# Gated cross-attention block with a ternary-weight, Hadamard-rotated feed-forward layer

A Trainium2 kernel in raw Bass, and a series of changes to it. Each change is traced through the code, then its result is given.

The kernel runs eight batch items, one per `b`, through layer norm, gated cross-attention with four head groups, and a feed-forward layer with quantised weights and activations. PE does the matmuls and most of the transposes, ACT the activations and many PSUM copies, DVE the elementwise steps and reductions, and Pool the masks, `pow` factors and half of two of the Hadamard stages. SP, ACT and Pool issue the DMAs. Each engine has its own straight-line program, and counted semaphores alone order them: every wait names how many increments of a producer must have arrived. Many buffers serve twice, for example `wf[1]` as `hqi` and `hqt`, and `tr2` for transposes and for the result of `down`.

## The inputs

The reference program's inputs, by name, type and shape:

~~~text
x: float32 [8, 128, 256]
ctx_2048: float32 [8, 128, 256]
L0_xattn_Wi: float32 [768, 16]
L0_xattn_bi: float32 [16]
L0_xattn_Wf: float32 [768, 16]
L0_xattn_bf: float32 [16]
L0_xattn_ln_scale: float32 [256]
L0_ffn_w_gate: float32 [1024, 256]
L0_ffn_w_up: float32 [1024, 256]
L0_ffn_w_down: float32 [256, 1024]
~~~

## The kernel

This version passes the check below. Parts that the changes do not touch are left out, as marked.

~~~python
from contextlib import ExitStack
import numpy as np
import concourse.bass as bass
from concourse import mybir
P = 128
B, S, E, NH = 8, 128, 256, 16
DH = E // NH
I = 1024
NJ = 4
HG = NH // NJ
EC = E // P
IC = I // P
VW = 32
EPS_LN, EPS_M, EPS_Q = 1e-5, 1e-6, 1e-5
QB = 128.0
MAGIC = 12582912.0
LOWEST = -3.0e38
HC = P // DH
FIRST = P + 6 * 2 * NH + 4 * NH + 2 + HC
SECOND = P + E + HG * S
ALU = mybir.AluOpType
ACT = mybir.ActivationFunctionType
AX = mybir.AxisListType
F32 = mybir.dt.float32
BF16 = mybir.dt.bfloat16
def after(eng, sem, count):
    if isinstance(count, int) and count <= 0:
        return
    eng.wait_ge(sem, count)
def build(nc, x_h, ctx_h, ctxt_h, first_h, second_h, wg_h, wu_h, wd_h, out_h, scratch):
    with ExitStack() as ctx:
        def sb(name, shape, dt=F32):
            return ctx.enter_context(nc.sbuf_tensor(name, shape, dt))
        def sem(name):
            return ctx.enter_context(nc.semaphore(name))
        bank = [ctx.enter_context(nc.psum_tensor(f"bank{i}", [P, 512], F32)) for i in range(4)]
        pair = [ctx.enter_context(nc.psum_tensor(f"pair{i}", [P, 1024], F32)) for i in range(2)]
# ... lines 38 to 52 left out
        identb = sb("identb", [P, P], BF16)
        indb = sb("indb", [12, HG * S], BF16)
        ones = sb("ones", [P, P])
        mhalf = sb("mhalf", [P, NH])
# ... lines 57 to 60 left out
        qt = sb("qt", [P, EC, B, S])
        logits = sb("logits", [P, 2, HG, B, NJ])
        gm = sb("gm", [P, 2, S])
        parts = sb("parts", [P, 3, 2, S], BF16)
        rest = sb("rest", [P, 2, 2, S])
        enm = sb("enm", [P, HG, B, NJ])
        vsum = sb("vsum", [P, B * NH])
        vaug = sb("vaug", [P, B * NH, VW])
        glhs = sb("glhs", [15, B * NJ, S], BF16)
        grhs = sb("grhs", [15, HG, B * NJ, S], BF16)
        qblk = sb("qblk", [P, 2, EC, HC, S])
        dt_ = sb("dt", [P, NJ, HG * S])
        dtiles = [dt_[:, j, :] for j in range(NJ)] + [v[:, 32 * j:32 * j + 32, :].rearrange("p h d -> p (h d)")
                                                      for j in range(NJ)]
        cmat = sb("cmat", [P, NJ, HG * S])
        hsq = sb("hsq", [P, 2, NH, DH])
        small = sb("small", [P, 2, 8, NH])
# ... lines 78 to 83 left out
        logf, fcum, mrun, mrow = (cmat[:, 3, S * n:S * n + S] for n in range(4))
        hts = sb("hts", [P, HG * S])
        stats2 = sb("stats2", [P, 2, 6])
        mv2 = sb("mv2", [P, 2, 2])
# ... lines 88 to 91 left out
        yq = sb("yq", [P, 2, E])
        xq = sb("xq", [P, B, E], BF16)
        wf = [sb(f"wf{n}", [P, 2048]) for n in range(3)]
        wneg = sb("wneg", [P, 2048], BF16)
# ... lines 96 to 100 left out
        usc = sb("usc", [P, B])
        xqt = sb("xqt", [P, B, EC, P], BF16)
        sg = wf[0].rearrange("p (u n) -> p u n", u=2)
        hqi = wf[1][:, 0:512].bitcast(BF16)
        hqt = wf[1][:, 512:1024].bitcast(BF16)
        inter = qt[:, 0, :, :].rearrange("p b s -> p (b s)")
        bf1 = cmat[:, 0:2, :].rearrange("p a n -> p (a n)")
        bf2 = cmat[:, 2:4, :].rearrange("p a n -> p (a n)")
        bf3 = v[:, 0:I // DH, :].rearrange("p h d -> p (h d)")
        it = dt_[:, 0:2, :].rearrange("p a n -> p (a n)")
        hq = dt_[:, 2:4, :].rearrange("p a n -> p (a n)")
        ftiny = sb("ftiny", [P, 2, 6])
        outb = sb("outb", [P, 2, E])
        first_in = sem("first_in")
        second_in = sem("second_in")
        ctxt_in = sem("ctxt_in")
        v_in = sem("v_in")
        pool_const = sem("pool_const")
        zero_ok = sem("zero_ok")
        identb_ok = sem("identb_ok")
        indb_ok = sem("indb_ok")
        wkv_ok = sem("wkv_ok")
        stats_ok = sem("stats_ok")
        mv_ok = sem("mv_ok")
        veps_ok = sem("veps_ok")
        rstd_ok = sem("rstd_ok")
        xn_ok = sem("xn_ok")
        qtp_ok = sem("qtp_ok")
        qt_ok = sem("qt_ok")
# ... lines 130 to 136 left out
        fln_ok = sem("fln_ok")
        gate_step = sem("gate_step")
        mrow_ok = sem("mrow_ok")
        mrowt_ok = sem("mrowt_ok")
        enm_ok = sem("enm_ok")
        parts_ok = sem("parts_ok")
        ind_in = sem("ind_in")
        parts_out = sem("parts_out")
        rows_in = sem("rows_in")
        low_in = [sem(f"low_in{k}") for k in range(2)]
        vsum_ok = sem("vsum_ok")
        vaug_ok = sem("vaug_ok")
        wabs_ok = sem("wabs_ok")
        wtot_ok = sem("wtot_ok")
        wmean_ok = sem("wmean_ok")
        wthr_ok = sem("wthr_ok")
        wneg_ok = sem("wneg_ok")
        wq_ok = sem("wq_ok")
        q_ok = sem("q_ok")
# ... lines 156 to 186 left out
        yq_ok = sem("yq_ok")
        xq_ok = sem("xq_ok")
        xqt_in = [sem(f"xqt_in{b}") for b in range(B)]
        gate_ok = sem("gate_ok")
        up_ok = sem("up_ok")
# ... lines 192 to 204 left out
        hk_ok = sem("hk_ok")
        hq_ok = sem("hq_ok")
        hqi_ok = sem("hqi_ok")
        hqtp_ok = sem("hqtp_ok")
        hqt_ok = sem("hqt_ok")
        down_ok = sem("down_ok")
        outb_ok = sem("outb_ok")
        x_in = [sem(f"x_in{n}") for n in range(2)]
        wf_in = [sem(f"wf_in{n}") for n in range(3)]
        out_done = [sem(f"out_done{u}") for u in range(2)]
        block = ctx.enter_context(nc.Block())
        qk_bank = bank[0:4]
# ... lines 217 to 219 left out
        gate2, up2 = bank[0:2], bank[2:4]
        tr2, had2 = pair[0], pair[1]
        groups = [(b, j) for b in range(B) for j in range(NJ)]
        NG = len(groups)
        def stage(eng, to, src, half, gap, done):
            s4, d4 = (t[:, 512 * half:512 * half + 512].rearrange("p (a m n) -> p m a n", m=2, n=P * gap)
                      for t in (src, to))
            for m, op in enumerate((ALU.add, ALU.subtract)):
                eng.tensor_tensor(d4[:, m, :, :], s4[:, 0, :, :], s4[:, 1, :, :], op).then_inc(done, 1)
        @block.sync
        def _(sp):
            for n in range(2):
                sp.dma_start(x[:, 4 * n:4 * n + 4, :], x_h[:, 4 * n:4 * n + 4, :]).then_inc(x_in[n], 16)
            sp.dma_start(second[:, :], second_h).then_inc(second_in, 16)
            sp.dma_start(v[:, :, :], ctx_h).then_inc(v_in, 16)
            for n, w_h in enumerate((wg_h, wu_h, wd_h)):
                sp.dma_start(wf[n][:, :], w_h).then_inc(wf_in[n], 16)
            sp.wait_ge(indb_ok, 1)
            for h in range(HG):
                sp.dma_start(grhs[0:12, h, :, :], indb[:, S * h:S * h + S].rearrange("r (o s) -> r o s", o=1)
                             .to_broadcast([12, B * NJ, S])).then_inc(ind_in, 16)
            sp.wait_ge(parts_ok, 3)
            sp.dma_start(scratch, parts[:, :, :, :]).then_inc(parts_out, 16)
            sp.wait_ge(parts_out, 16)
            sp.wait_ge(pool_const, 3)
            sp.dma_start(grhs[12:15, :, :, :].rearrange("n h g s -> n (h g) s"),
                         scratch[:, :, 1, :].rearrange("p n s -> n p s")).then_inc(rows_in, 16)
            sp.dma_start(glhs[0:4, :, :], scratch[:, 0, 0, :].rearrange("(h g) t -> h g t", h=HG)
                         ).then_inc(rows_in, 16)
            for b in range(-(B - 2), B):
                if b + B - 2 < B:
                    c = b + B - 2
                    sp.wait_ge(xq_ok, c + 1)
                    sp.dma_start_transpose(xqt[:, c, :, :], xq[:, c, :]).then_inc(xqt_in[c], 16)
                if b >= 0:
                    sp.wait_ge(outb_ok, b + 1)
                    sp.dma_start(out_h[:, b, :], outb[:, b % 2, :]).then_inc(out_done[b % 2], 16)
            for u in range(2):
                sp.wait_ge(out_done[u], 16 * B // 2)
        @block.scalar
        def _(act):
            act.dma_start(first[:, :], first_h).then_inc(first_in, 16)
            act.dma_start(ctxt[:, :, :, :], ctxt_h).then_inc(ctxt_in, 16)
            for b in range(B):
                act.wait_ge(qtp_ok, b + 1)
                nc.scalar.copy(qt[:, :, b, :], bank[4 + b % 2][:, 0:E].rearrange("p (c s) -> p c s", c=EC)
                               ).then_inc(qt_ok, 1)
            def head_blocks(b):
                after(act, qk_ok, NJ * (b - 1))
                for h in range(HC):
                    nc.scalar.activation(qblk[:, b % 2, :, h, :], qt[:, :, b, :], ACT.Copy, scale=mask[:, h:h + 1]
                                         ).then_inc(q_ok, 1)
            def abs_sum(n):
                act.wait_ge(wf_in[n], 16)
                after(act, wabs_ok, n)
                nc.scalar.activation(wneg[:, :], wf[n][:, :], ACT.Abs, accum_out=wsum[:, n:n + 1]
                                     ).then_inc(wabs_ok, 1)
            act.wait_ge(logitp_ok, 1)
            nc.scalar.copy(logit_rows, bank[0][:, :]).then_inc(logitr_ok, 1)
            abs_sum(0)
            act.wait_ge(gatep_ok, 1)
            nc.scalar.activation(fabs[:, :], bank[3][:, 0:S], ACT.Abs, bias=bias[:, 1:2]).then_inc(fabs_ok, 1)
            act.wait_ge(fabs_ok, 1)
            nc.scalar.activation(fexp[:, :], fabs[:, :], ACT.Exp, scale=-1.0).then_inc(fexp_ok, 1)
            act.wait_ge(fexp_ok, 1)
            nc.scalar.activation(fln[:, :], fexp[:, :], ACT.Ln, bias=1.0).then_inc(fln_ok, 1)
            act.wait_ge(first_in, 16)
            act.wait_ge(qt_ok, B)
            head_blocks(0)
            act.wait_ge(mrowt_ok, 1)
            nc.scalar.activation(enm[:, :, :, :].rearrange("p h b j -> p (h b j)"), bank[1][:, 0:P], ACT.Exp,
                                 scale=-1.0).then_inc(enm_ok, 1)
            abs_sum(1)
            abs_sum(2)
            head_blocks(1)
            def evacuate(b):
                act.wait_ge(pv_ok, NJ * (b + 1))
                after(act, nat_ok, b)
                nc.scalar.copy(hts[:, :], pvt[:, :]).then_inc(hts_ok, 1)
            def square(b):
                act.wait_ge(nat_ok, b + 1)
                after(act, hvar_ok, b - 1)
                nc.scalar.activation(hsq[:, b % 2, :, :], nat[:, :, 0:DH], ACT.Square).then_inc(hsq_ok, 1)
                after(act, hln_ok, b - 1)
                nc.scalar.copy(hn[:, b % 2, :, :], nat[:, :, 0:DH + 1]).then_inc(hn_ok, 1)
            def exps(b):
                if b == 1:
                    act.wait_ge(vaug_ok, 1)
                for j in range(NJ):
                    n = NJ * b + j
                    act.wait_ge(expo_ok, n + 1)
                    after(act, c_ok, n - 2 * NJ + 1)
                    nc.scalar.activation(dtiles[n % (2 * NJ)], expo_bank[n % 2][:, :], ACT.Exp).then_inc(exp_ok, 1)
            exps(0)
            for b in range(B + 1):
                if b >= 1:
                    square(b - 1)
                if b + 1 < B:
                    exps(b + 1)
                if b == 0:
                    evacuate(b)
                if b + 2 < B:
                    head_blocks(b + 2)
                if 0 < b < B:
                    evacuate(b)
            def silu(b):
                act.wait_ge(gate_ok, b + 1)
                after(act, inter_ok, b - 1)
                for hf in range(2):
                    nc.scalar.activation(sg[:, b % 2, 512 * hf:512 * hf + 512], gate2[hf][:, :], ACT.Silu,
                                         scale=gsc[:, b:b + 1]).then_inc(silu_ok, 1)
            def channels(b, half):
                act.wait_ge(itp_ok, 2 * b + 1 + half)
                after(act, had_ok, b)
                nc.scalar.copy(it[:, 512 * half:512 * half + 512], tr2[:, 512 * half:512 * half + 512]
                               ).then_inc(it_ok, 1)
            for i in range(-3, B + 1):
                if 0 <= i - 1:
                    act.wait_ge(hqtp_ok, i)
                    after(act, down_ok, i - 1)
                    nc.scalar.copy(hqt[:, :], tr2.bitcast(BF16)[:, 0:I]).then_inc(hqt_ok, 1)
                if i + 3 < B:
                    silu(i + 3)
                if 0 <= i < B:
                    act.wait_ge(hk_ok, i + 1)
                    after(act, hqi_ok, i)
                    nc.scalar.activation(hq[:, :], had2[:, :], ACT.Copy, bias=MAGIC, scale=ftiny[:, i % 2, 3:4]
                                         ).then_inc(hq_ok, 1)
                if 0 <= i + 1 < B:
                    channels(i + 1, 0)
                    channels(i + 1, 1)
        @block.gpsimd
        def _(pool):
            nc.gpsimd.memset(ones[:, :], 1.0).then_inc(pool_const, 1)
            nc.gpsimd.memset(mhalf[:, :], -0.5).then_inc(pool_const, 1)
            for n in range(2):
                sl = slice(4 * n, 4 * n + 4)
                pool.wait_ge(mv_ok, 4 * n + 4)
                nc.gpsimd.tensor_scalar(veps[:, sl], mv[:, sl, 1], EPS_LN, 1.0, ALU.add, ALU.mult
                                        ).then_inc(veps_ok, 1)
                pool.wait_ge(veps_ok, n + 1)
                pool.wait_ge(pool_const, 2)
                nc.gpsimd.tensor_tensor(rstd[:, sl], veps[:, sl], mhalf[:, 0:4], ALU.pow).then_inc(rstd_ok, 1)
            nc.gpsimd.memset(glhs[:, :, :], 1.0).then_inc(pool_const, 1)
            nc.gpsimd.memset(vaug[:, :, DH:VW], 0.0).then_inc(zero_ok, 1)
            pool.wait_ge(zero_ok, 1)
            nc.gpsimd.memset(vaug[:, :, DH:DH + 1], 1.0).then_inc(pool_const, 1)
            pool.wait_ge(vsum_ok, 2)
            nc.gpsimd.tensor_tensor(vaug[:, :, 0:DH], v[:, :, :],
                                    vsum[:, :].rearrange("p (h o) -> p h o", o=1).to_broadcast([P, B * NH, DH]),
                                    ALU.add).then_inc(vaug_ok, 1)
            pool.wait_ge(parts_out, 16)
            pool.wait_ge(pool_const, 3)
            for k in range(1, 3):
                pool.dma_start(glhs[HG * k:HG * k + HG, :, :],
                               scratch[:, k, 0, :].rearrange("(h g) t -> h g t", h=HG)).then_inc(low_in[k - 1], 16)
            def select(b, j):
                n = NJ * b + j
                pool.wait_ge(exp_ok, n + 1)
                d = dtiles[n % (2 * NJ)].rearrange("p (h s) -> p h s", h=HG)
                nc.gpsimd.affine_select(out=d, in_=d, compare_op=ALU.is_ge, fill=0.0, base=0,
                                        pattern=[[0, HG], [1, S]], channel_multiplier=-1).then_inc(mask_ok, 1)
            def head_factor(b, half):
                u = b % 2
                sl = slice(8 * half, 8 * half + 8)
                if half == 0:
                    pool.wait_ge(hvr_ok, b + 1)
                    after(pool, hout_ok, b - 1)
                    nc.gpsimd.tensor_scalar(small[:, u, 5, :], small[:, u, 4, :], 1.0 / DH, EPS_M, ALU.mult,
                                            ALU.add).then_inc(hve_ok, 1)
                    pool.wait_ge(hve_ok, b + 1)
                nc.gpsimd.tensor_tensor(small[:, u, 6, sl], small[:, u, 5, sl], mhalf[:, sl], ALU.pow
                                        ).then_inc(hrs_ok, 1)
                if half == 1:
                    pool.wait_ge(hrs_ok, 2 * b + 2)
                    nc.gpsimd.tensor_tensor(small[:, u, 7, :], small[:, u, 6, :], small[:, u, 1, :], ALU.mult
                                            ).then_inc(hfac_ok, 1)
            def rstd_ffn(b):
                u = b % 2
                pool.wait_ge(mv2_ok, b + 1)
                after(pool, yk_ok, 3 * (b - 1))
                nc.gpsimd.tensor_scalar(veps2[:, u:u + 1], mv2[:, u, 1:2], EPS_LN, 1.0, ALU.add, ALU.mult
                                        ).then_inc(veps2_ok, 1)
                pool.wait_ge(veps2_ok, b + 1)
                nc.gpsimd.tensor_tensor(rstd2[:, u:u + 1], veps2[:, u:u + 1], mhalf[:, 0:1], ALU.pow
                                        ).then_inc(rstd2_ok, 1)
            for b in range(-1, B + 2):
# ... lines 407 to 412 left out
                if 0 <= b - 2 < B - 2:
                    rstd_ffn(b - 2)
            for b in range(B):
                pool.wait_ge(bf1_ok, 2 * b + 1)
                after(pool, bf3d_ok, 2 * b)
                stage(nc.gpsimd, bf2, bf1, 1, 2, bf2d_ok)
                pool.wait_ge(bf2d_ok, 2 * (b + 1))
                after(pool, itp_ok, 2 * b)
                stage(nc.gpsimd, bf3, bf2, 1, 1, bf3d_ok)
                if b == 2:
                    head_factor(B - 1, 0)
                    head_factor(B - 1, 1)
                    rstd_ffn(B - 2)
                if b == 3:
                    rstd_ffn(B - 1)
        @block.tensor
        def _(pe):
            pe.wait_ge(first_in, 16)
            def part_logits(w, src):
                for hf in range(2):
                    for c in range(EC):
                        q = 2 * NH * (EC * hf + c)
                        last = nc.tensor.matmul(bank[0][q:q + 2 * NH, :], w[:, c, :], src[:, c, 4 * hf:4 * hf + 4, :],
                                                start=(w is wkv), stop=(w is wgate))
                return last
# ... lines 438 to 462 left out
            def exponent(n):
                after(pe, exp_ok, n - 1)
                nc.tensor.matmul(expo_bank[n % 2][:, :], glhs[:, n, :], grhs[:, :, n, :], start=True, stop=True
                                 ).then_inc(expo_ok, 1)
            def scores(b):
                for j in range(NJ):
                    c, half = divmod(j, 2)
                    after(pe, c_ok, NJ * (b - 1) + j + 1)
                    pe.wait_ge(q_ok, HC * (b + 1))
                    nc.tensor.matmul(qk_bank[j][:, :], ctxt[:, c, b, :],
                                     qblk[:, b % 2, c, HG * half:HG * half + HG, :], start=True, stop=True
                                     ).then_inc(qk_ok, 1)
            def values(b, j):
                pe.wait_ge(c_ok, NJ * b + j + 1)
                after(pe, hts_ok, b)
                for h in range(HG):
                    last = nc.tensor.matmul(pvt[VW * h:VW * h + VW, S * j:S * j + S],
                                            vaug[:, NH * b + HG * j + h, :], cmat[:, j, S * h:S * h + S],
                                            start=True, stop=True)
                last.then_inc(pv_ok, 1)
            def natural(b):
                pe.wait_ge(hts_ok, b + 1)
                after(pe, hsq_ok, b)
                after(pe, hn_ok, b)
                if b == 0:
                    pe.wait_ge(wmean_ok, 1)
                for j in range(NJ):
                    last = nc.tensor.transpose(bank[7][:, P * j:P * j + P], hts[:, P * j:P * j + P], ident[:, :])
                last.then_inc(nat_ok, 1)
            pe.wait_ge(enm_ok, 1)
            pe.wait_ge(gate_step, 4)
            scores(0)
            pe.wait_ge(rows_in, 16 * 2)
            for k in range(2):
                pe.wait_ge(low_in[k], 16)
            pe.wait_ge(ind_in, 16 * HG)
            for n in range(NJ):
                exponent(n)
            for b in range(B):
                if b >= 1:
                    scores(b)
                if b == 0:
                    pe.wait_ge(pool_const, 1)
                    pe.wait_ge(wabs_ok, 3)
                    nc.tensor.matmul(bank[7][:, 0:3], ones[:, :], wsum[:, :], start=True, stop=True
# ... lines 508 to 510 left out
                if b == 0:
                    pe.wait_ge(pool_const, 4)
                    pe.wait_ge(vaug_ok, 1)
                    for j in range(NJ):
# ... lines 515 to 521 left out
            def transposed(b, half):
                if half == 0:
                    pe.wait_ge(bf3_ok, 2 * (b + 1))
                    after(pe, hqt_ok, b - 1)
                else:
                    pe.wait_ge(bf3d_ok, 2 * (b + 1))
                    after(pe, outb_ok, b - 1)
                for k in range(4 * half, 4 * half + 4):
                    last = nc.tensor.transpose(tr2[:, P * k:P * k + P], bf3[:, P * k:P * k + P], ident[:, :])
                last.then_inc(itp_ok, 1)
            def project(b, n):
                banks = gate2 if n == 0 else up2
                if n == 0:
                    pe.wait_ge(xqt_in[b], 16)
                    after(pe, silu_ok, 2 * b)
                else:
                    after(pe, inter_ok, b)
                for hf in range(2):
                    for c in range(EC):
                        last = nc.tensor.matmul(banks[hf][:, :], xqt[:, b, c, :],
                                                wq[n][:, I * c + 512 * hf:I * c + 512 * hf + 512],
                                                start=(c == 0), stop=(c == EC - 1))
                last.then_inc(gate_ok if n == 0 else up_ok, 1)
            def hadamard(b):
                after(pe, hq_ok, b)
                for k in range(IC):
                    if k % (IC // 2) == 0:
                        pe.wait_ge(it_ok, 2 * b + 1 + 2 * k // IC)
                    last = nc.tensor.matmul(had2[:, P * k:P * k + P], it[:, P * k:P * k + P], had[:, :],
                                            start=True, stop=True)
                last.then_inc(had_ok, 1)
            def ints_transposed(b):
                pe.wait_ge(hqi_ok, b + 1)
                pe.wait_ge(it_ok, min(2 * b + 3, 2 * B))
                for k in range(IC):
                    last = nc.tensor.transpose(tr2.bitcast(BF16)[:, P * k:P * k + P], hqi[:, P * k:P * k + P],
                                               identb[:, :])
                last.then_inc(hqtp_ok, 1)
            def down(b):
                pe.wait_ge(hqt_ok, b + 1)
                pe.wait_ge(it_ok, 2 * min(b + 2, B))
                for k in range(IC):
                    last = nc.tensor.matmul(tr2[:, 512:512 + E], hqt[:, P * k:P * k + P],
                                            wq[2][:, E * k:E * k + E], start=(k == 0), stop=(k == IC - 1))
                last.then_inc(down_ok, 1)
            pe.wait_ge(identb_ok, 1)
            pe.wait_ge(c_ok, NG)
            pe.wait_ge(exp_ok, NG)
            pe.wait_ge(wq_ok, 3)
            for i in range(-3, B + 1):
# ... lines 572 to 590 left out
        def _(dve):
            for n in range(2):
# ... lines 593 to 604 left out
                for b in range(4 * n, 4 * n + 4):
                    nc.vector.tensor_scalar(xn[:, b, :], x[:, b, :], mv[:, b, 0:1], rstd[:, b:b + 1],
                                            ALU.subtract, ALU.mult).then_inc(xn_ok, 1)
            dve.wait_ge(second_in, 16)
            nc.vector.tensor_copy(indb[:, :], ind[:, :]).then_inc(indb_ok, 1)
# ... lines 610 to 614 left out
            for n in range(2):
                nc.vector.tensor_copy(logits[:, 1 - n, :, :, :].rearrange("p h b j -> p b j h"),
                                      bank[2].rearrange("p (b w) -> p b w", b=16)[:, 0:B, NH * (1 - n):NH * (2 - n)]
                                      .rearrange("p b (j h) -> p b j h", h=HG)).then_inc(logit_ok, 1)
            ig, fg = bank[0][:, 0:S], bank[3][:, 0:S]
            dve.wait_ge(gatep_ok, 1)
# ... lines 621 to 624 left out
            dve.wait_ge(fln_ok, 1)
            nc.vector.tensor_tensor(logf[:, :], fmin[:, :], fln[:, :], ALU.subtract).then_inc(gate_step, 1)
            dve.wait_ge(gate_step, 2)
            dve.wait_ge(pool_const, 1)
            nc.vector.tensor_tensor_scan(fcum[:, :], ones[:, :], logf[:, :], 0.0, ALU.mult, ALU.add
                                         ).then_inc(gate_step, 1)
            dve.wait_ge(gate_step, 3)
            nc.vector.scalar_tensor_tensor(out=gm[:, 0, :], in0=ig, scalar=bias[:, 0:1], in1=fcum[:, :],
                                           op0=ALU.add, op1=ALU.subtract).then_inc(gate_step, 1)
            dve.wait_ge(gate_step, 4)
            nc.vector.tensor_tensor_scan(mrun[:, :], gm[:, 0, :], gm[:, 0, :], LOWEST, ALU.max, ALU.max
# ... lines 636 to 648 left out
            def thresholds():
                dve.wait_ge(wtot_ok, 1)
                nc.vector.tensor_scalar(wmean[:, :], bank[7][:, 0:3], 1.0 / (E * I), EPS_Q, ALU.mult, ALU.max
                                        ).then_inc(wmean_ok, 1)
                dve.wait_ge(wmean_ok, 1)
                nc.vector.tensor_scalar(wthr[:, 0, :], wmean[:, :], 0.5, None, ALU.mult).then_inc(wthr_ok, 1)
                nc.vector.tensor_scalar(wthr[:, 1, :], wmean[:, :], -0.5, None, ALU.mult).then_inc(wthr_ok, 1)
                dve.wait_ge(wthr_ok, 2)
            def quantise_weight(n):
                after(dve, wq_ok, n)
                nc.vector.tensor_scalar(wneg[:, :], wf[n][:, :], wthr[:, 1, n:n + 1], None, ALU.is_lt
                                        ).then_inc(wneg_ok, 1)
                dve.wait_ge(wneg_ok, n + 1)
                nc.vector.scalar_tensor_tensor(out=wq[n][:, :], in0=wf[n][:, :], scalar=wthr[:, 0, n:n + 1],
                                               in1=wneg[:, :], op0=ALU.is_gt, op1=ALU.subtract
                                               ).then_inc(wq_ok, 1)
            def weighted(b, j):
                dve.wait_ge(mask_ok, NJ * b + j + 1)
                dve.wait_ge(qk_ok, NJ * b + j + 1)
                after(dve, pv_ok, NJ * (b - 1) + j + 1)
                nc.vector.tensor_tensor(cmat[:, j, :], qk_bank[j][:, :], dtiles[(NJ * b + j) % (2 * NJ)],
                                        ALU.mult).then_inc(c_ok, 1)
# ... lines 671 to 729 left out
            def token_step(b, n):
# ... lines 731 to 744 left out
                elif n == 2:
                    dve.wait_ge(yrec_ok, b + 1)
                    nc.vector.tensor_scalar(ti[:, 3:4], ti[:, 2:3], rstd2[:, u:u + 1], QB, ALU.mult, ALU.mult
                                            ).then_inc(yk_ok, 1)
                elif n == 3:
                    dve.wait_ge(yk_ok, 3 * (b + 1))
                    nc.vector.tensor_scalar(yq[:, u, :], y[:, u, :], ti[:, 3:4], MAGIC, ALU.mult, ALU.add
                                            ).then_inc(yq_ok, 1)
                elif n == 4:
                    dve.wait_ge(yq_ok, b + 1)
                    nc.vector.tensor_scalar(xq[:, b, :], yq[:, u, :], MAGIC, QB - 1, ALU.subtract, ALU.min
                                            ).then_inc(xq_ok, 1)
            def finish(head=-1, residual=-1, token=-1):
                for n in range(7):
                    if head >= 0:
                        head_step(head, n)
                    if residual >= 0:
                        residual_step(residual, n)
                    if token >= 0:
                        token_step(token, n)
            def product(b):
                dve.wait_ge(silu_ok, 2 * (b + 1))
                dve.wait_ge(up_ok, b + 1)
                after(dve, bf1_ok, 2 * b)
                for hf in range(2):
                    last = nc.vector.tensor_tensor(inter[:, 512 * hf:512 * hf + 512], up2[hf][:, :],
                                                   sg[:, b % 2, 512 * hf:512 * hf + 512], ALU.mult)
                last.then_inc(inter_ok, 1)
            def first_stage(b, half):
                dve.wait_ge(inter_ok, b + 1)
                after(dve, bf2_ok, 2 * b)
                after(dve, bf2d_ok, 2 * b)
                nc.vector.tensor_tensor(bf1[:, 512 * half:512 * half + 512], inter[:, 0:512], inter[:, 512:I],
                                        ALU.subtract if half else ALU.add).then_inc(bf1_ok, 1)
            def later_stages(b):
                dve.wait_ge(bf1_ok, 2 * (b + 1))
                after(dve, bf3_ok, 2 * b)
                stage(nc.vector, bf2, bf1, 0, 2, bf2_ok)
                dve.wait_ge(bf2_ok, 2 * (b + 1))
                after(dve, itp_ok, 2 * b)
                stage(nc.vector, bf3, bf2, 0, 1, bf3_ok)
            def hidden_scale(b, c):
                ft = ftiny[:, b % 2, :]
                dve.wait_ge(had_ok, b + 1)
                nc.vector.tensor_reduce(ft[:, 0:1], had2[:, :], AX.X, ALU.max, apply_absolute_value=True
                                        ).then_inc(hmax_ok, 1)
                if c < B:
                    first_stage(c, 1)
                dve.wait_ge(hmax_ok, b + 1)
                nc.vector.tensor_scalar(ft[:, 1:2], ft[:, 0:1], usc[:, b:b + 1], EPS_Q, ALU.mult, ALU.max
                                        ).then_inc(hclip_ok, 1)
                dve.wait_ge(hclip_ok, b + 1)
                nc.vector.reciprocal(ft[:, 2:3], ft[:, 1:2]).then_inc(hrec_ok, 1)
                nc.vector.tensor_scalar(ft[:, 4:5], ft[:, 1:2], wmean[:, 2:3], 1.0 / QB, ALU.mult, ALU.mult
                                        ).then_inc(hrec_ok, 1)
                dve.wait_ge(hrec_ok, 2 * (b + 1))
                nc.vector.tensor_scalar(ft[:, 3:4], ft[:, 2:3], usc[:, b:b + 1], QB, ALU.mult, ALU.mult
                                        ).then_inc(hk_ok, 1)
                if c < B:
                    first_stage(c, 0)
            def hidden_ints(b):
                dve.wait_ge(hq_ok, b + 1)
                after(dve, hqtp_ok, b)
                nc.vector.tensor_scalar(hqi[:, :], hq[:, :], MAGIC, QB - 1, ALU.subtract, ALU.min
                                        ).then_inc(hqi_ok, 1)
            def result(b):
                u = b % 2
                dve.wait_ge(down_ok, b + 1)
                after(dve, out_done[u], 16 * (b // 2))
                nc.vector.scalar_tensor_tensor(out=outb[:, u, :], in0=tr2[:, 512:512 + E],
                                               scalar=ftiny[:, u, 4:5], in1=x1[:, b, :], op0=ALU.mult,
                                               op1=ALU.add).then_inc(outb_ok, 1)
            for b in range(B):
                for j in range(NJ):
                    weighted(b, j)
                if b == 0:
                    thresholds()
                finish(b - 1, b - 2, b - 3)
                if b < 3:
                    quantise_weight(b)
            for b in range(3):
                product(b)
                if b < 2:
                    first_stage(b, 1)
                    first_stage(b, 0)
                    later_stages(b)
            for i in range(B + 1):
                if i < B:
                    hidden_scale(i, i + 2)
                if i == 0:
                    finish(head=B - 1, residual=B - 2)
                if i == 1:
                    finish(residual=B - 1)
                if 0 <= i - 1:
                    result(i - 1)
                if i < B:
                    hidden_ints(i)
                if i + 3 < B:
                    product(i + 3)
                if i + 2 < B:
                    later_stages(i + 2)
                if i <= 2:
                    finish(token=B - 3 + i)
def kernel(**inputs):
    import concourse.bacc as bacc
    from concourse.bass_utils import run_bass_kernel_spmd as run
# ... lines 851 to 858 left out
    h128 = (1 - 2 * bits).astype(np.float32)
    bias = np.stack([np.broadcast_to(f[k].reshape(NJ, HG).T[:, None, :], (HG, B, NJ)).reshape(P)
                     for k in ("L0_xattn_bi", "L0_xattn_bf")], axis=1)
    head_mask = (i128[:, None] // DH == np.arange(HC)).astype(np.float32) / np.float32(np.sqrt(DH))
    indicator = np.zeros((P, HG * S), np.float32)
    indicator[0:3 * HG] = np.repeat(np.tile(np.eye(HG, dtype=np.float32), (3, 1)), S, axis=1)
    arrays = {
# ... lines 866 to 868 left out
        "first_in_dram": np.concatenate([
            np.eye(P, dtype=np.float32),
            wif.reshape(3 * EC, P, 2 * NH).transpose(1, 0, 2).reshape(P, 6 * 2 * NH),
            np.kron(np.eye(2, dtype=np.float32), np.tile(np.eye(2 * NH, dtype=np.float32), (EC, 1))), bias, head_mask], axis=1),
# ... lines 873 to 880 left out
    args = [nc.dram_tensor(k, a.shape, mybir.dt.from_np(a.dtype), kind="ExternalInput").ap()
            for k, a in arrays.items()]
    out = nc.dram_tensor("out_dram", (S, B, E), F32, kind="ExternalOutput").ap()
    scratch = nc.dram_tensor("parts_scratch", (P, 3, 2, S), BF16, kind="Internal").ap()
    build(nc, *args, out, scratch)
    r = run(nc, [arrays], core_ids=[0])
    return np.ascontiguousarray(r.results[0]["out_dram"].transpose(1, 0, 2))
~~~

## The check

Each version is built for the chip and then run in the instruction-level simulator with its race detector on. The run must end, and the outputs must be finite and agree with the reference within bounds. A version can fail by a data race (a PSUM bank conflict among them), a semaphore race, a deadlock, NaN or inf, wrong values, a read of memory that it has not written, or a refusal by the build. The simulator fills memory that was never written with NaN and refuses most reads of bytes that still belong to an earlier tile.

## Change 1, to the kernel above

~~~diff
--- before.py
+++ after.py
@@ -246,14 +246,12 @@
                          scratch[:, :, 1, :].rearrange("p n s -> n p s")).then_inc(rows_in, 16)
             sp.dma_start(glhs[0:4, :, :], scratch[:, 0, 0, :].rearrange("(h g) t -> h g t", h=HG)
                          ).then_inc(rows_in, 16)
-            for b in range(-(B - 2), B):
-                if b + B - 2 < B:
-                    c = b + B - 2
-                    sp.wait_ge(xq_ok, c + 1)
-                    sp.dma_start_transpose(xqt[:, c, :, :], xq[:, c, :]).then_inc(xqt_in[c], 16)
-                if b >= 0:
-                    sp.wait_ge(outb_ok, b + 1)
-                    sp.dma_start(out_h[:, b, :], outb[:, b % 2, :]).then_inc(out_done[b % 2], 16)
+            for b in range(B):
+                sp.wait_ge(xq_ok, b + 1)
+                sp.dma_start_transpose(xqt[:, b, :, :], xq[:, b, :]).then_inc(xqt_in[b], 16)
+            for b in range(B):
+                sp.wait_ge(outb_ok, b + 1)
+                sp.dma_start(out_h[:, b, :], outb[:, b % 2, :]).then_inc(out_done[b % 2], 16)
             for u in range(2):
                 sp.wait_ge(out_done[u], 16 * B // 2)
         @block.scalar
~~~

The change splits the sync queue's interleaved loop in two, so that all B transposes of xq into xqt are issued before the first store of outb to out_h. Two things are to be checked: whether xq_ok can reach B without any out_done increment having been posted, and whether result(b) still overwrites each half of outb only after the store that reads it has finished.

`token_step(b, 4)` on DVE posts `xq_ok` once per `b`. The first DVE loop runs tokens 0 to 4 through `finish(b - 1, b - 2, b - 3)`. Tokens 5, 6 and 7 run at the ends of iterations 0, 1 and 2 of the last loop, so the eighth increment falls in iteration 2. Apart from SP's tail, only `result(b)` waits on `out_done`, with `16 * (b // 2)`. Until then DVE has issued `result(0)` and `result(1)`, whose count is 0, so `after` returns at once. `result(2)` stands in iteration 3. All eight transposes can be issued before any store.

The store of `b` waits for `outb_ok` at `b + 1`, so it follows `result(b)`. `result(b)` in turn waits for `b // 2` complete stores of its half, which are those of `b - 2`, `b - 4` and so on. Only one store per half is in flight, so no count of 16 mixes two stores. Each half is free before it is overwritten, and SP's last wait, 64 per half, counts four stores.

Verdict: it passes the check.

Result: the version passed the check.

## Change 2, on top of change 1

~~~diff
--- before.py
+++ after.py
@@ -143,7 +143,6 @@
         ind_in = sem("ind_in")
         parts_out = sem("parts_out")
         rows_in = sem("rows_in")
-        low_in = [sem(f"low_in{k}") for k in range(2)]
         vsum_ok = sem("vsum_ok")
         vaug_ok = sem("vaug_ok")
         wabs_ok = sem("wabs_ok")
@@ -274,7 +273,6 @@
                                      ).then_inc(wabs_ok, 1)
             act.wait_ge(logitp_ok, 1)
             nc.scalar.copy(logit_rows, bank[0][:, :]).then_inc(logitr_ok, 1)
-            abs_sum(0)
             act.wait_ge(gatep_ok, 1)
             nc.scalar.activation(fabs[:, :], bank[3][:, 0:S], ACT.Abs, bias=bias[:, 1:2]).then_inc(fabs_ok, 1)
             act.wait_ge(fabs_ok, 1)
@@ -287,9 +285,12 @@
             act.wait_ge(mrowt_ok, 1)
             nc.scalar.activation(enm[:, :, :, :].rearrange("p h b j -> p (h b j)"), bank[1][:, 0:P], ACT.Exp,
                                  scale=-1.0).then_inc(enm_ok, 1)
-            abs_sum(1)
-            abs_sum(2)
-            head_blocks(1)
+            abs_sum(0)
+            act.wait_ge(parts_out, 16)
+            act.wait_ge(pool_const, 3)
+            for k in range(1, 3):
+                act.dma_start(glhs[HG * k:HG * k + HG, :, :],
+                              scratch[:, k, 0, :].rearrange("(h g) t -> h g t", h=HG)).then_inc(rows_in, 16)
             def evacuate(b):
                 act.wait_ge(pv_ok, NJ * (b + 1))
                 after(act, nat_ok, b)
@@ -308,7 +309,10 @@
                     act.wait_ge(expo_ok, n + 1)
                     after(act, c_ok, n - 2 * NJ + 1)
                     nc.scalar.activation(dtiles[n % (2 * NJ)], expo_bank[n % 2][:, :], ACT.Exp).then_inc(exp_ok, 1)
+            abs_sum(1)
+            abs_sum(2)
             exps(0)
+            head_blocks(1)
             for b in range(B + 1):
                 if b >= 1:
                     square(b - 1)
@@ -366,11 +370,6 @@
             nc.gpsimd.tensor_tensor(vaug[:, :, 0:DH], v[:, :, :],
                                     vsum[:, :].rearrange("p (h o) -> p h o", o=1).to_broadcast([P, B * NH, DH]),
                                     ALU.add).then_inc(vaug_ok, 1)
-            pool.wait_ge(parts_out, 16)
-            pool.wait_ge(pool_const, 3)
-            for k in range(1, 3):
-                pool.dma_start(glhs[HG * k:HG * k + HG, :, :],
-                               scratch[:, k, 0, :].rearrange("(h g) t -> h g t", h=HG)).then_inc(low_in[k - 1], 16)
             def select(b, j):
                 n = NJ * b + j
                 pool.wait_ge(exp_ok, n + 1)
@@ -417,11 +416,11 @@
                 pool.wait_ge(bf2d_ok, 2 * (b + 1))
                 after(pool, itp_ok, 2 * b)
                 stage(nc.gpsimd, bf3, bf2, 1, 1, bf3d_ok)
-                if b == 2:
+                if b == 1:
                     head_factor(B - 1, 0)
                     head_factor(B - 1, 1)
                     rstd_ffn(B - 2)
-                if b == 3:
+                if b == 2:
                     rstd_ffn(B - 1)
         @block.tensor
         def _(pe):
@@ -490,9 +489,7 @@
             pe.wait_ge(enm_ok, 1)
             pe.wait_ge(gate_step, 4)
             scores(0)
-            pe.wait_ge(rows_in, 16 * 2)
-            for k in range(2):
-                pe.wait_ge(low_in[k], 16)
+            pe.wait_ge(rows_in, 16 * 4)
             pe.wait_ge(ind_in, 16 * HG)
             for n in range(NJ):
                 exponent(n)
~~~

The change moves two glhs loads from Pool's queue to ACT's, counts them on rows_in, reorders abs_sum and head_blocks(1), and runs Pool's last head_factor and rstd_ffn calls one iteration earlier. Two things are to be checked: whether rows_in at 16 * 4 means all four loads have landed, and whether DVE can post hvr_ok and mv2_ok for those calls without a later Pool stage.

SP posts 16 on `rows_in` for `grhs[12:15, :, :, :]` and 16 for `glhs[0:4, :, :]`; ACT posts 16 each for rows 4 to 7 and 8 to 11. The sum is 64, so `pe.wait_ge(rows_in, 16 * 4)` needs every increment, and a full count means landed data (the Trainium skill, "DMA: Bandwidth & Descriptors"). ACT's loads wait for `parts_out` and for the `glhs` memset. What ACT posts afterwards on `wabs_ok`, `q_ok` and `exp_ok`, PE awaits only behind this wait.

Pool's calls at `b == 1` need `finish(head=B - 1, residual=B - 2)`, behind `hidden_scale(0, 2)`. Its `first_stage` calls wait for `bf2d_ok` at 4, from Pool's stages 0 and 1, already issued. Stage 2 opens on `bf1_ok` at 5, posted after `had_ok` 1, so `had_ok` 1 needs none of it. `rstd_ffn(B - 1)` needs `finish(residual=B - 1)`, behind `hidden_scale(1, 3)`: `bf2d_ok` at 6 comes from stages 0 to 2, and stage 3 opens on `bf1_ok` at 7, posted after `had_ok` 2. No later stage is needed.

Verdict: it passes the check.

Result: the version passed the check.

## Change 3, on top of change 2

~~~diff
--- before.py
+++ after.py
@@ -245,12 +245,14 @@
                          scratch[:, :, 1, :].rearrange("p n s -> n p s")).then_inc(rows_in, 16)
             sp.dma_start(glhs[0:4, :, :], scratch[:, 0, 0, :].rearrange("(h g) t -> h g t", h=HG)
                          ).then_inc(rows_in, 16)
-            for b in range(B):
-                sp.wait_ge(xq_ok, b + 1)
-                sp.dma_start_transpose(xqt[:, b, :, :], xq[:, b, :]).then_inc(xqt_in[b], 16)
-            for b in range(B):
-                sp.wait_ge(outb_ok, b + 1)
-                sp.dma_start(out_h[:, b, :], outb[:, b % 2, :]).then_inc(out_done[b % 2], 16)
+            for b in range(-(B - 2), B):
+                if b + B - 2 < B:
+                    c = b + B - 2
+                    sp.wait_ge(xq_ok, c + 1)
+                    sp.dma_start_transpose(xqt[:, c, :, :], xq[:, c, :]).then_inc(xqt_in[c], 16)
+                if b >= 0:
+                    sp.wait_ge(outb_ok, b + 1)
+                    sp.dma_start(out_h[:, b, :], outb[:, b % 2, :]).then_inc(out_done[b % 2], 16)
             for u in range(2):
                 sp.wait_ge(out_done[u], 16 * B // 2)
         @block.scalar
@@ -823,13 +825,12 @@
                     first_stage(b, 1)
                     first_stage(b, 0)
                     later_stages(b)
+            finish(head=B - 1)
             for i in range(B + 1):
                 if i < B:
                     hidden_scale(i, i + 2)
-                if i == 0:
-                    finish(head=B - 1, residual=B - 2)
-                if i == 1:
-                    finish(residual=B - 1)
+                if i < 2:
+                    finish(residual=B - 2 + i)
                 if 0 <= i - 1:
                     result(i - 1)
                 if i < B:
~~~

The change interleaves the sync queue's transposes and output stores again, and moves finish(head=B - 1) on DVE ahead of the loop over hidden_scale. Two things are to be checked: whether Pool can reach head_factor(B - 1, 0) on increments that need nothing from DVE after that finish, and whether the stores behind the last two transposes post out_done before any result call that xq_ok depends on needs it.

Before `head_factor(B - 1, 0)`, Pool's stages for `b == 1` wait for `bf1_ok` at 3, `itp_ok` at 2 and Pool's own counts. `first_stage(1, 1)` posts the third `bf1_ok`, and DVE's `later_stages(1)` itself waits for `itp_ok` at 2. Both lie ahead of `finish(head=B - 1)` on DVE, so Pool reaches the call and serves it. `rstd_ffn(B - 2)` then waits for the residual step of iteration 0, behind `hidden_scale(0, 2)`, whose `first_stage` calls need `bf2d_ok` at 4, already posted by Pool's stages 0 and 1. Stage 2 opens on `bf1_ok` at 5, posted after `had_ok` 1, so `had_ok` 1 does not need it.

SP now issues transposes 0 to 6, store 0, transpose 7 and store 1. Tokens 6 and 7 post `xq_ok` 7 and 8 at the ends of iterations 1 and 2. `result(0)` and `result(1)` precede them there, with an `out_done` count of 0, and post the `outb_ok` that stores 0 and 1 need. `result(2)` and `result(3)`, in iterations 3 and 4, wait for these two stores, which nothing then holds back.

Verdict: it passes the check.

Result: the version passed the check.

## Change 4, on top of change 2

~~~diff
--- before.py
+++ after.py
@@ -273,6 +273,7 @@
                                      ).then_inc(wabs_ok, 1)
             act.wait_ge(logitp_ok, 1)
             nc.scalar.copy(logit_rows, bank[0][:, :]).then_inc(logitr_ok, 1)
+            abs_sum(0)
             act.wait_ge(gatep_ok, 1)
             nc.scalar.activation(fabs[:, :], bank[3][:, 0:S], ACT.Abs, bias=bias[:, 1:2]).then_inc(fabs_ok, 1)
             act.wait_ge(fabs_ok, 1)
@@ -823,13 +824,12 @@
                     first_stage(b, 1)
                     first_stage(b, 0)
                     later_stages(b)
+            finish(head=B - 1)
             for i in range(B + 1):
                 if i < B:
                     hidden_scale(i, i + 2)
-                if i == 0:
-                    finish(head=B - 1, residual=B - 2)
-                if i == 1:
-                    finish(residual=B - 1)
+                if i < 2:
+                    finish(residual=B - 2 + i)
                 if 0 <= i - 1:
                     result(i - 1)
                 if i < B:
~~~

The change adds an abs_sum(0) call early in the ACT program, beside the later one, and moves finish(head=B - 1) on DVE ahead of the hidden_scale loop. Two things are to be checked: whether wabs_ok at 3 means that all three columns of wsum are written and wneg is free, and whether Pool can reach head_factor(B - 1, 0) without anything DVE posts after that finish.

The early `abs_sum(0)` posts the first `wabs_ok`. The later one calls `after(act, wabs_ok, n)` with n = 0, which returns at once; it writes `wneg` again and posts the second. `abs_sum(1)` waits for 1, which the early call already gave. Nothing holds its write of `wneg` until the later `abs_sum(0)` has finished, and its place in the queue alone does not make it wait for that, so two writes of one buffer are unordered. `abs_sum(2)`, waiting for 2, is one short likewise, and `pe.wait_ge(wabs_ok, 3)` counts `abs_sum(1)` as the third, leaving column 2 of `wsum` uncounted. Both come later than the first pair.

Pool reaches `head_factor(B - 1, 0)` on `bf1_ok` at 3, from `first_stage(1, 1)`, and `itp_ok` at 2, which DVE's `later_stages(1)` itself awaits. Both precede `finish(head=B - 1)`, so this place holds.

Nobody reads the absolute values in `wneg` before `quantise_weight` rewrites it, so the overlap itself would cost a chip no value; the race detector refuses it.

Verdict: it fails with a data race.

Result: the version failed with a data race.

~~~text
RaceCondition: Single-core race (core 0)
WRITE(wneg) without proper synchronization with prior op WRITE(wneg) which is Activation instruction #25, but this WRITE is only synchronized with Activation instructions through #15.
Prior Instruction I-147 : ACT Activation wait:S[wf_in0]>=16 out=[dt.bfloat16@wneg_set:[[2048, 128], [1, 2048]], dt.float32@wsum_set:[[3, 128], [1, 1]]] in=[dt.float32@wf0_set:[[2048, 128], [1, 2048]], 0, 1, 0] func=ActivationFunctionType.Abs  update:S[wabs_ok]++1
Current Instruction I-154 : ACT Activation wait:S[wabs_ok]>=1 out=[dt.bfloat16@wneg_set:[[2048, 128], [1, 2048]], dt.float32@wsum_set+1:[[3, 128], [1, 1]]] in=[dt.float32@wf1_set:[[2048, 128], [1, 2048]], 0, 1, 0] func=ActivationFunctionType.Abs  update:S[wabs_ok]++1
~~~
